# Regrouping of the x-side product matmuls across recurrence steps, with the matching start flag and input-difference timing

A Trainium2 kernel in Tile, reviewed for correctness before it was run.

## The reference

~~~python
import numpy as np
import jax
import jax.numpy as jnp
def _softmax(x, axis=-1):
    return jax.nn.softmax(x, axis=axis)
def _gelu(x):
    return jax.nn.gelu(x, approximate=True)
def _silu(x):
    return jax.nn.silu(x)
def _sigmoid(x):
    return jax.nn.sigmoid(x)
def _layernorm(x, axis=-1, eps=1e-05):
    m = jnp.mean(x, axis=axis, keepdims=True)
    v = jnp.var(x, axis=axis, keepdims=True)
    return (x - m) / jnp.sqrt(v + eps)
def _scatter_add(tgt, idx, src, axis=0):
    return tgt.at[idx].add(src)
def _segment_sum(src, seg, n):
    return jax.ops.segment_sum(src, seg, n)
kernel_name = 'mk_cond_resid_d1_seqx_r2_0a40cd'
def setup_inputs(seed: int=0):
    np.random.seed(seed)
    _w = jnp.asarray
    def _rec_inputs():
        import jax
        import jax.numpy as jnp
        _rk = jax.random.key(seed)
        x = -0.000125 + 0.9999 * jax.random.normal(jax.random.fold_in(_rk, 1), (8, 512, 512), jnp.float32)
        _lenS = 512 - jax.random.randint(jax.random.fold_in(_rk, 7), (8,), 0, max(1, 512 // 4) + 1, jnp.int32)
        _lenS2 = 512 - jax.random.randint(jax.random.fold_in(_rk, 8), (8,), 0, max(1, 512 // 4) + 1, jnp.int32)
        cond_1024 = -0.00493535 + 1.00056 * jax.random.normal(jax.random.fold_in(_rk, 11), (8, 512), jnp.float32)
        return (x, cond_1024)
    x, cond_1024 = _rec_inputs()
    def _L0_cond_setup():
        import jax, jax.numpy as jnp
        import numpy as np
        INPUT_DIM = 512
        LATENT_DIM = 512
        key = jax.random.key(seed)
        ks = jax.random.split(key, 8)
        B, T = (64, 256)
        concat_dim = INPUT_DIM + LATENT_DIM
        s = lambda fan_in: 1.0 / np.sqrt(fan_in)
        return {'x': jax.random.normal(ks[0], (B, T, INPUT_DIM), dtype=jnp.float32), 'h0': jax.random.normal(ks[1], (B, LATENT_DIM), dtype=jnp.float32), 'w_W': jax.random.uniform(ks[2], (concat_dim, 2 * LATENT_DIM), jnp.float32, -s(concat_dim), s(concat_dim)), 'w_b': jax.random.uniform(ks[3], (2 * LATENT_DIM,), jnp.float32, -s(concat_dim), s(concat_dim)), 'wx_W': jax.random.uniform(ks[4], (INPUT_DIM, LATENT_DIM), jnp.float32, -s(INPUT_DIM), s(INPUT_DIM)), 'wx_b': jax.random.uniform(ks[5], (LATENT_DIM,), jnp.float32, -s(INPUT_DIM), s(INPUT_DIM)), 'wh_W': jax.random.uniform(ks[6], (LATENT_DIM, LATENT_DIM), jnp.float32, -s(LATENT_DIM), s(LATENT_DIM)), 'wh_b': jax.random.uniform(ks[7], (LATENT_DIM,), jnp.float32, -s(LATENT_DIM), s(LATENT_DIM))}
    _L0_cond_all = _L0_cond_setup()
    _L0_cond_in = {k: v for k, v in _L0_cond_all.items() if k in ('w_W', 'w_b', 'wx_W', 'wx_b', 'wh_W', 'wh_b')}
    del _L0_cond_all
    return {'x': x, 'cond_1024': cond_1024, 'L0_cond_w_W': _L0_cond_in['w_W'], 'L0_cond_w_b': _L0_cond_in['w_b'], 'L0_cond_wx_W': _L0_cond_in['wx_W'], 'L0_cond_wx_b': _L0_cond_in['wx_b'], 'L0_cond_wh_W': _L0_cond_in['wh_W'], 'L0_cond_wh_b': _L0_cond_in['wh_b']}
def reference(x, cond_1024, L0_cond_w_W, L0_cond_w_b, L0_cond_wx_W, L0_cond_wx_b, L0_cond_wh_W, L0_cond_wh_b):
    import jax
    import jax.numpy as jnp
    def _L0_cond_ref(x, h0, w_W, w_b, wx_W, wx_b, wh_W, wh_b):
        import jax, jax.numpy as jnp
        import numpy as np
        INPUT_DIM = 512
        LATENT_DIM = 512
        xT = jnp.swapaxes(x, 0, 1)
        def step(h, x_t):
            fused = jax.nn.sigmoid(jnp.concatenate([x_t, h], axis=-1) @ w_W + w_b)
            hidden_state, output_state = jnp.split(fused, 2, axis=-1)
            memory_state = x_t @ wx_W + wx_b + hidden_state * (h @ wh_W + wh_b)
            h_new = output_state * h + (1.0 - output_state) * jnp.tanh(memory_state)
            return (h_new, h_new)
        _, hs = jax.lax.scan(step, h0, xT)
        return jnp.swapaxes(hs, 0, 1)
    x = x + _L0_cond_ref(x, cond_1024, L0_cond_w_W, L0_cond_w_b, L0_cond_wx_W, L0_cond_wx_b, L0_cond_wh_W, L0_cond_wh_b)
    return x
_drawn_inputs = setup_inputs
def setup_inputs(seed=0):
    import zlib
    import numpy as np
    out = dict(_drawn_inputs(seed))
    spreads = {}
    factors = {'L0_cond_w_b': 25.789, 'L0_cond_wx_b': 2.765, 'L0_cond_wh_b': 5.617}
    for name, (base, spread) in spreads.items():
        noise = np.random.default_rng([zlib.crc32(name.encode()), seed]).standard_normal(out[name].shape)
        drawn = base * np.exp(spread * noise) if base else spread * noise
        out[name] = jnp.asarray(drawn.astype(out[name].dtype))
    for name, factor in factors.items():
        out[name] = (out[name] * factor).astype(out[name].dtype)
    return out
~~~

## The kernel before

This version passed the check below.

~~~python
from contextlib import ExitStack
import concourse.bass as bass
import concourse.tile as tile
from concourse import mybir
from concourse._compat import with_exitstack
F32 = mybir.dt.float32
BF16 = mybir.dt.bfloat16
AF = mybir.ActivationFunctionType
ALU = mybir.AluOpType
PSUM = bass.MemoryType.PSUM
P = 128
NQ = 4
GS = 4
B = 8
HU = 64
DVE_FILL = 23
IDLE = 4
LAST = 4
SYNC = mybir.DependencyInfo(mybir.DependencyClass.Sync, mybir.DependencyReason.DATA)
ORDER = "A0 A1 A2 A3 D0 D1 D2 D3 H2 H3"
FIRST = "A0 x A1 x A2 x A3 D0 D1 D2 D3 H0 H1 H2 H3"
BANKS = {"A": 256, "D": 128, "H": 64}
HALF = 192
WIDE = 384
SUMS = ((2,), (2,), (2, 1), (2, 1), (1,), (1, 3), (3,), (3, 3))
Q01, Q23 = slice(0, 64), slice(64, 128)
COLS = slice(64, 448)
SC = slice(128, 512)
XP = {"A": slice(0, 256), "X": slice(256, 384), "D": slice(384, 512), "H": slice(512, 576)}
@with_exitstack
def tile_cond_rnn_residual(
    ctx: ExitStack,
    tc: tile.TileContext,
    x: bass.AP,
    xh: bass.AP,
    wx_d: bass.AP,
    wa_d: bass.AP,
    wd_d: bass.AP,
    wd3_d: bass.AP,
    bias_d: bass.AP,
    out: bass.AP,
    TC: int,
):
    nc = tc.nc
    NCH = x.shape[0]
    T = NCH * TC
    NG = T // GS
    const = ctx.enter_context(tc.tile_pool(name="const", bufs=1))
    xin_p = ctx.enter_context(tc.tile_pool(name="xin", bufs=4))
    out_p = ctx.enter_context(tc.tile_pool(name="outp", bufs=3))
    work = ctx.enter_context(tc.tile_pool(name="work", bufs=4))
    psum = ctx.enter_context(tc.tile_pool(name="psum", bufs=1, space=PSUM))
    xins = {}
    NX = NQ * TC * B // 2
    head = const.tile([P, NX + NQ * B], F32, name="head")
    nc.scalar.dma_start(out=head, in_=xh)
    hin = head[:, NX:].rearrange("p (k b) -> p k b", k=NQ)
    def load_x(c, half=slice(0, 2)):
        if c < NCH:
            if c not in xins:
                xins[c] = xin_p.tile([P, 2, NQ, TC * B // 2], F32, tag="xin", name=f"xin_{c}")
            nc.sync.dma_start(
                out=xins[c][:, half], in_=x[c].rearrange("p (e k n) -> p e k n", e=2, k=NQ)[:, half]
            )
    def x_of(c, k, t, n):
        e, t = divmod(t, TC // 2)
        if c == 0 and e == 0:
            first = head[:, :NX].rearrange("p (k n) -> p k n", k=NQ)
            return first[:, k, t * B : (t + n) * B]
        return xins[c][:, e, k, t * B : (t + n) * B]
    rows4 = const.tile([P, 512], F32, name="rows4")
    nc.vector.memset(rows4, 0.0)
    nc.scalar.dma_start(out=rows4[0:128:32], in_=bias_d)
    wx = const.tile([P, NQ, NQ, 384], F32, name="wx")
    for k in range(NQ):
        nc.sync.dma_start(out=wx[:, k], in_=wx_d[k])
    wa = const.tile([P, NQ, NQ, 256], F32, name="wa")
    for k in range(NQ):
        nc.sync.dma_start(out=wa[:, k], in_=wa_d[k])
    wd = const.tile([P, NQ, NQ, 128], F32, name="wd")
    nc.sync.dma_start(out=wd[:, :3], in_=wd_d)
    nc.sync.dma_start(out=wd[:, 3], in_=wd3_d)
    load_x(0, 1)
    def pair(n, name, rows, slots):
        return const.tile([P, 2, rows, slots], F32, name=name).rearrange("p c n s -> p n c s")
    NH = 2 * GS
    hT = [[pair(n, f"hT{n}{i}", 32, 3) for i in range(NH)] for n in "AB"]
    md0 = [[pair(n, f"md0{n}{i}", 32, m) for i in range(2)] for n, m in (("A", 2), ("B", 3))]
    md1 = [[pair(n, f"md1{n}{i}", 32, m) for i in range(2)] for n, m in (("A", 2), ("B", 3))]
    hd0 = [[pair(n, f"hd0{n}{i}", B, 3) for i in range(2)] for n in "AB"]
    zeros = const.tile([P, 512], F32, name="zeros")
    nc.vector.memset(zeros, 0.0)
    none = const.tile([P, 128], BF16, name="none")
    nc.vector.memset(none, 0.0)
    ones = const.tile([P, NQ, 32], F32, name="ones")
    nc.vector.memset(ones, 0.0)
    for j in range(NQ):
        nc.vector.memset(ones[32 * j : 32 * j + 1, j], 1.0)
    nc.scalar.activation(const.tile([P, 1], F32, name="table"), zeros[:, :1], AF.Sigmoid)
    for n, t_ in enumerate(hd0[0] + hd0[1] + md0[0] + md0[1] + hT[0] + hT[1] + md1[1]):
        (nc.vector if n < DVE_FILL else nc.gpsimd).memset(t_, 0.0)
    for t_ in md0[1]:
        nc.gpsimd.memset(t_[:, :, :, 1], 1.0)
    for t_ in hd0[0] + hd0[1]:
        nc.gpsimd.memset(t_[:, :, :, 1], -1.0)
    idle = const.tile([P, IDLE], F32, name="idle")
    tw = [const.tile([P, 2, 2, WIDE], F32, name=f"tw{n}") for n in range(4)]
    sx = [[const.tile([P, 2, GS * B], F32, name=f"sx{n}{q}") for q in range(2)] for n in range(4)]
    step_bias = const.tile([P, HALF], F32, name="stepbias")
    xs = [const.tile([P, 576], F32, name=f"xs{n}") for n in range(2)]
    u2 = const.tile([P, WIDE], F32, name="u2")
    u3 = const.tile([P, WIDE], F32, name="u3")
    both = const.tile([P, WIDE], F32, name="both")
    def state(hf, i, slot=2):
        s = i % GS
        return hT[hf][i % NH][:, B * s : B * s + B, :, slot]
    ctx.enter_context(tc.manual_schedule())
    banks = [
        {n: psum.tile([P, w], F32, name=f"{n}{q}") for n, w in BANKS.items()}
        for q in range(2)
    ]
    xps = [psum.tile([P, 512], F32, name=f"xp{q}") for q in range(2)]
    def mm(out_, lhsT, rhs, start=False):
        nc.tensor.matmul(
            out_, lhsT, rhs, start=start, stop=False, skip_group_check=True
        )
    for t_ in list(banks[0].values()) + list(banks[1].values()):
        mm(t_, none, none[:, :1].broadcast_to([P, t_.shape[1]]), start=True)
    def warm():
        mm(xps[1], zeros[:, :128], zeros)
    mm(xps[1], zeros[:, :128], zeros, start=True)
    warm()
    mm(xps[0], ones.rearrange("p j m -> p (j m)"), rows4, start=True)
    bias = const.tile([P, 512], F32, name="bias")
    nc.vector.tensor_copy(bias, xps[0])
    for t_ in xs:
        nc.gpsimd.memset(t_[:, :64], 0.0)
        nc.gpsimd.tensor_copy(t_[:, 64:128], bias[:, :64])
        nc.gpsimd.tensor_copy(t_[:, 512:], bias[:, 448:])
    for hf in range(2):
        for slot in (0, 2):
            nc.vector.tensor_copy(
                state(hf, 0, slot), hin[:, 2 * hf : 2 * hf + 2].rearrange("p c b -> p b c")
            )
    written = {}
    def act(key, out_, in_, func, **kw):
        inst = nc.scalar.activation(out_, in_, func, **kw).ins
        if key in written:
            tc.declare_no_dep(inst, written[key], reason="ordered through VectorE")
        written[key] = inst
        return inst
    def seed(g):
        nc.scalar.copy(xps[g % 2][:, COLS], bias[:, COLS])
    def prefill(g):
        c, t0 = divmod(g * GS, TC)
        for k in range(NQ):
            for j in range(NQ):
                mm(
                    xps[g % 2][32 * j : 32 * j + 32, 64:448],
                    x_of(c, k, t0, GS),
                    wx[:, k, j, :],
                )
            yield
    def prefill_two():
        yield from prefill(2)
        yield from prefill(3)
    def source(g, c0, c1):
        return xs[g % 2][:, c0:c1] if g else xps[0][:, c0 - 64 : c1 - 64]
    def spread(g, names):
        for n in names:
            skip = 64 if n == "A" and not g else 0
            nc.scalar.copy(banks[g % 2][n][:, skip:], source(g, XP[n].start + skip, XP[n].stop))
    def turn_x(g, e):
        c0 = XP["X"].start + 32 * e
        nc.vector.transpose(md1[e // 2][g % 2][:, :, e % 2, 1 + e // 2], source(g, c0, c0 + 32))
    def wx_of(kh, nh):
        return wx[:, 2 * kh : 2 * kh + 2, 2 * nh : 2 * nh + 2]
    def x_half(o, n, kh):
        return x_of(o // 2, slice(2 * kh, 2 * kh + 2), 8 * (o % 2) + GS * n, GS)
    def weight_sum(n, k=slice(0, 2), j=slice(0, 2)):
        a, b = [
            (wx_of(0, 1), wx_of(0, 0)),
            (wx_of(1, 1), tw[0]),
            (wx_of(1, 1), wx_of(0, 1)),
            (wx_of(1, 0), tw[1]),
        ][n]
        at = (slice(0, P), k, j)
        nc.vector.tensor_tensor(tw[n][at], a[at], b[at], ALU.subtract)
    def x_sum(o, n):
        t_ = [q[o % 2] for q in sx]
        a, b, op = [
            (x_half(o, 1, 0), x_half(o, 1, 1), ALU.add),
            (t_[0], x_half(o, 0, 0), ALU.subtract),
            (x_half(o, 0, 0), x_half(o, 1, 0), ALU.subtract),
            (x_half(o, 0, 1), t_[1], ALU.subtract),
        ][n]
        nc.gpsimd.tensor_tensor(t_[n], a, b, op)
    def products(o):
        t_ = [q[o % 2] for q in sx]
        p1 = (0, x_half(o, 0, 0), wx_of(0, 0))
        p2 = (0, x_half(o, 0, 1), wx_of(1, 0))
        p3 = (0, t_[3], wx_of(1, 1))
        p4 = (1, x_half(o, 1, 1), tw[3])
        p6 = (0, t_[1], tw[1])
        p7 = (1, t_[2], tw[2])
        def pair(left, right, k, c0=0, c1=WIDE):
            for j in range(NQ):
                bank, lhs, rhs = left if j < 2 else right
                mm(
                    xps[bank][32 * j : 32 * j + 32, COLS.start + c0 : COLS.start + c1],
                    lhs[:, k],
                    rhs[:, k, j % 2, c0:c1],
                    start=right is p7 and k == 0 and j >= 2,
                )
        def shared(k):
            for j in range(NQ):
                c0 = HALF * (1 - j // 2)
                mm(
                    xps[j // 2][32 * j : 32 * j + 32, COLS.start : COLS.start + HALF],
                    t_[0][:, k],
                    tw[0][:, k, j % 2, c0 : c0 + HALF],
                )
        pair(p1, p7, 0)
        yield
        pair(p1, p7, 1)
        yield
        pair(p2, p6, 0)
        yield
        pair(p2, p6, 1)
        yield
        pair(p4, p3, 0, 0, 288)
        yield
        pair(p4, p3, 0, 288)
        shared(0)
        yield
        shared(1)
        pair(p4, p3, 1, 0, 96)
        yield
        pair(p4, p3, 1, 96)
        yield
    def take(it, n=None):
        while n is None or n > 0:
            if next(it, it) is it:
                return
            n = None if n is None else n - 1
    def x_side():
        for o in range(2, NG // 2):
            yield from products(o)
    seed(1)
    take(prefill(0))
    warm()
    later = x_side()
    first = {1: prefill(1), 2: prefill_two()}
    weight_sum(0)
    spread(0, "HDA")
    for e in range(NQ):
        turn_x(0, e)
    pool_done = {}
    summed = []
    for i in range(T):
        g, s = divmod(i, GS)
        c, t = divmod(i, TC)
        ps = banks[g % 2]
        if t == 0 and c > 0:
            load_x(c + 3)
        if t == 0:
            ot = out_p.tile([P, TC, NQ, B], F32, tag="ot", name=f"ot_{c}")
        for n in (ORDER if i else FIRST).split():
            if n == "x":
                take(first[1], 1)
                continue
            bank, k = n[0], int(n[1])
            hs = hT[k // 2][i % NH][:, :, k % 2, 2]
            to, w_ = {
                "A": (ps["A"], wa) if k < 2 else (ps["A"][:, 64:], wa[:, :, :, 64:]),
                "D": (ps["D"], wd),
                "H": (ps["H"], wa[:, :, :, :64]),
            }[bank]
            if bank == "A" and i == 0:
                to, w_ = xps[0][:, :HALF], wa[:, :, :, 64:]
            for j in range(NQ):
                mm(to[32 * j : 32 * j + 32, :], hs, w_[:, k, j])
        if 1 <= i < 4:
            take(first[2], 2 if i == 3 else 3)
        else:
            take(later if i else first[1], 1)
        rows = slice(B * s, B * s + B)
        def scan(c_, out_, d0, d1):
            return nc.vector.tensor_tensor_scan(
                *[t_[:, :, c_].rearrange("p n c s -> p (n c s)") for t_ in (out_, d0, d1)],
                0.0,
                ALU.mult,
                ALU.add,
            ).ins
        pa = ps["A"][:, HU:] if i else xps[0][:, :HALF]
        raw = {
            "h": (pa[:, :HU], ps["H"]),
            "z": (pa[:, HU : 2 * HU], ps["D"][:, :HU]),
            "r": (pa[:, 2 * HU :], ps["D"][:, HU:]),
        }
        def turned(n, hf):
            t_ = work.tile([P, 2, 32], F32, tag=f"t{n}{hf}", name=f"t{n}{hf}_{i}")
            inst = nc.vector.transpose(t_.rearrange("p c n -> p (c n)"), raw[n][hf]).ins
            return t_[:, :, rows], inst
        r_done = [None, None]
        h_done = [None, None]
        def turn_r(hf):
            tr, _ = turned("r", hf)
            r_done[hf] = act(
                ("r", hf, g % 2, s),
                md0[hf][g % 2][:, rows, :, 1 + hf].rearrange("p n c -> p c n"),
                tr,
                AF.Sigmoid,
            )
        def turn_h(hf):
            inst = nc.vector.transpose(
                md1[hf][g % 2][:, :, :, hf].rearrange("p n c -> p c n"), raw["h"][hf]
            ).ins
            h_done[hf] = inst
            if hf == 0 and i + 1 - NH in pool_done:
                tc.add_manual_dep(inst, pool_done[i + 1 - NH].name, SYNC)
        def turn_z(hf):
            tz, _ = turned("z", hf)
            inst = nc.vector.memset(idle[:, IDLE - 2 + hf : IDLE - 1 + hf], 0.0).ins
            tc.add_manual_dep(inst, h_done[hf].name, SYNC)
            act(
                ("zc", hf, i % 2),
                hd0[hf][i % 2][:, :, :, 2].rearrange("p n c -> p c n"),
                tz,
                AF.Sigmoid,
                scale=-1.0,
            )
        def turn_part():
            nc.vector.transpose(md1[1][g % 2][:, :, :, 0].rearrange("p n c -> p c n"), ps["A"][:, :HU])
        ms = [
            work.tile([P, 2, B, 2 + hf], F32, tag=f"m{hf}", name=f"m{hf}_{i}").rearrange("p c n s -> p n c s")
            for hf in range(2)
        ]
        def memory(hf, q):
            c_ = slice(q, q + 1)
            scan(c_, ms[hf], md0[hf][g % 2][:, rows], md1[hf][g % 2][:, rows])
            act(("n", hf, q, i % NH), state(hf, i, 1)[:, :, c_], ms[hf][:, :, c_, 1 + hf], AF.Tanh)
        def update(hf, q):
            s1 = (i + 1) % GS
            new = hT[hf][(i + 1) % NH][:, B * s1 : B * s1 + B]
            return scan(slice(q, q + 1), new, hd0[hf][i % 2], hT[hf][i % NH][:, rows])
        turn_r(0)
        turn_h(0)
        turn_z(0)
        memory(0, 0)
        memory(0, 1)
        if i:
            turn_part()
        turn_r(1)
        update(0, 0)
        turn_h(1)
        turn_z(1)
        if i == 0:
            seed(2)
        memory(1, 0)
        update(0, 1)
        if i == T - 1:
            nc.gpsimd.tensor_tensor(
                ot[:, t, :2, :].rearrange("p c n -> p n c"),
                x_of(c, slice(0, 2), t, 1).rearrange("p c n -> p n c"),
                state(0, T),
                ALU.add,
            )
        memory(1, 1)
        update(1, 0)
        update(1, 1)
        for hf in range(2):
            act(("h", hf, (i + 1) % NH), state(hf, i + 1, 0), state(hf, i + 1), AF.Copy)
        if i < 3:
            load_x(i + 1)
        o, u = divmod(i, 2 * GS)
        nxt, two = o + 1 < NG // 2, o + 2 < NG // 2
        if i == 0:
            nc.scalar.copy(xs[1][:, SC], xps[1][:, COLS])
            spread(1, "H")
            turn_x(1, 0)
        add_ = nc.vector.tensor_tensor
        if u == 3 and o and nxt:
            add_(xs[0][Q23, SC], xps[0][Q23, COLS], both[Q23], ALU.add)
        elif u == 7 and two:
            nc.vector.tensor_copy(xs[0][Q01, SC], xps[0][Q01, COLS])
        elif u == 0 and o and nxt:
            add_(u3[Q23], xps[1][Q23, COLS], u2[Q23], ALU.add)
        ahead = 2 * o + (1 if u < 3 else 2 if u < 7 else 3)
        if ahead < NG:
            turn_x(ahead, (u + 1) % GS)
        lo = slice(COLS.start, COLS.start + HALF)
        if u == 0:
            spread(2 * o + 1, "D")
            if o and nxt:
                nc.scalar.copy(xps[0][Q01, lo], step_bias[Q01])
                nc.scalar.copy(xps[1][Q23, lo], step_bias[Q23])
        elif u == 1:
            spread(2 * o + 1, "A")
            if o == 0:
                seed(3)
        elif u == 2:
            if o == 0:
                nc.scalar.copy(xs[0][:, SC], xps[0][:, COLS])
            elif nxt:
                nc.scalar.copy(both[Q23, HALF:], xps[0][Q01, lo])
                nc.vector.tensor_copy(both[Q23, :HALF], xps[1][Q23, lo])
            if two:
                nc.scalar.copy(xps[0][Q01, COLS], bias[Q01, COLS])
        elif u == 3:
            if o == 0:
                nc.scalar.copy(xs[1][:, SC], xps[1][:, COLS])
            if two:
                x_sum(o + 2, 2)
        elif u == 4 and nxt:
            if o:
                add_(xs[1][Q01, SC], xps[1][Q01, COLS], u3[Q23], ALU.add)
            spread(2 * o + 2, "A")
            if two:
                x_sum(o + 2, 0)
        elif u == 5 and nxt:
            if o:
                add_(xs[1][Q23, SC], u3[Q23], both[Q23], ALU.add)
            if two:
                nc.scalar.copy(xps[0][Q23, COLS], xps[0][Q01, COLS])
                x_sum(o + 2, 1)
            spread(2 * o + 2, "D")
        elif u == 6 and nxt:
            spread(2 * o + 2, "H")
            if two:
                nc.vector.memset(xps[1][Q01, COLS], 0.0)
                x_sum(o + 2, 3)
        elif u == 7 and nxt:
            if two:
                nc.scalar.copy(u2[Q23], xps[0][Q23, COLS])
            spread(2 * o + 3, "H")
        if i < len(SUMS):
            for n in SUMS[i]:
                weight_sum(n, *divmod(summed.count(n), 2))
                summed.append(n)
        if i == 4:
            for to, c_ in ((Q01, slice(256, 448)), (Q23, slice(64, 256))):
                nc.vector.tensor_tensor(step_bias[to], bias[Q23, c_], bias[Q01, c_], ALU.subtract)
        for n in range(IDLE - 2):
            nc.vector.memset(idle[:, n : n + 1], 0.0)
        def add(hf, engine):
            return engine.tensor_tensor(
                ot[:, t, 2 * hf : 2 * hf + 2, :].rearrange("p c n -> p n c"),
                x_of(c, slice(2 * hf, 2 * hf + 2), t, 1).rearrange("p c n -> p n c"),
                state(hf, i + 1),
                ALU.add,
            ).ins
        def store(t0):
            n = NQ * B
            nc.sync.dma_start(
                out=out[c][:, n * t0 : n * (t + 1)],
                in_=ot[:, t0 : t + 1].rearrange("p t k b -> p (t k b)"),
            )
        if i == T - 1:
            add(1, nc.vector)
            store(TC - LAST)
            continue
        for hf in (1, 0):
            pool_done[i + 1] = add(hf, nc.gpsimd)
        if c == NCH - 1:
            if t == TC - LAST - 1:
                store(0)
        elif t == TC - 1:
            store(0)
            xins.pop(c)
_OUTS = [((8, 512, 512), "float32")]
def kernel(**inputs):
    import numpy as _np
    import concourse.bacc as _bacc
    import concourse.tile as _tile
    from concourse import mybir as _mybir
    from concourse.bass_utils import run_bass_kernel_spmd as _run
    f = {k: _np.ascontiguousarray(v) for k, v in inputs.items()}
    x = f["x"]
    Bn, T, D = x.shape
    TC = 16
    NCH = T // TC
    c_ = _np.ascontiguousarray
    def units(a):
        a = a.reshape((4, 4, 32) + a.shape[1:])
        a = _np.moveaxis(a, 1, 2)
        return a.reshape((128, 4) + a.shape[3:])
    w, wxm, whm = f["L0_cond_w_W"], f["L0_cond_wx_W"], f["L0_cond_wh_W"]
    wb_, wxb, whb = f["L0_cond_w_b"], f["L0_cond_wx_b"], f["L0_cond_wh_b"]
    def quads(a):
        return a.reshape(-1, 4, 128)
    def cat(*parts):
        return _np.concatenate([quads(a)[:, :, u] for a, u in parts], 2)
    half_a, half_b, both = slice(0, 64), slice(64, 128), slice(0, 128)
    r, z = w[:, :512], w[:, 512:]
    def chunks(a):
        return c_(units(a).swapaxes(0, 1))
    wx_d = chunks(cat((z[:D], half_a), (r[:D], half_a), (wxm, both), (z[:D], half_b), (r[:D], half_b)))
    wa_d = chunks(cat((whm, half_b), (whm, half_a), (z[D:], half_a), (r[D:], half_a)))
    wd = units(cat((z[D:], half_b), (r[D:], half_b)))
    wd_d, wd3_d = c_(wd[:, :3]), c_(wd[:, 3])
    rb, zb = wb_[:512], wb_[512:]
    bias_d = c_(
        cat((whb, half_a), (zb, half_a), (rb, half_a), (wxb, both), (zb, half_b), (rb, half_b), (whb, half_b))[0]
    )
    xd = units(_np.moveaxis(x, 2, 0))
    xd = xd.reshape(128, 4, Bn, NCH, 2, TC // 2).transpose(3, 0, 4, 1, 5, 2)
    xd = c_(xd).reshape(NCH, 128, 4 * TC * Bn)
    h0 = units(f["cond_1024"].T).reshape(128, 4 * Bn)
    xh_d = c_(_np.concatenate([xd[0, :, : 2 * TC * Bn], h0], 1))
    nc = _bacc.Bacc("TRN2", target_bir_lowering=False, num_devices=1)
    arrays, args = {}, []
    for name, a in (
        ("x", xd), ("xh", xh_d), ("wx", wx_d), ("wa", wa_d), ("wd", wd_d), ("wd3", wd3_d), ("bias", bias_d),
    ):
        arrays[f"in_{name}_dram"] = a
        args.append(
            nc.dram_tensor(f"in_{name}_dram", a.shape, _mybir.dt.from_np(a.dtype), kind="ExternalInput").ap()
        )
    args.append(nc.dram_tensor("out_0_dram", xd.shape, _mybir.dt.float32, kind="ExternalOutput").ap())
    with _tile.TileContext(nc) as tc:
        tile_cond_rnn_residual(tc, *args, TC)
    o = _run(nc, [arrays], core_ids=[0]).results[0]["out_0_dram"]
    o = o.reshape(NCH, 4, 32, TC, 4, Bn).transpose(5, 0, 3, 1, 4, 2)
    return c_(o).reshape(Bn, T, D)
~~~

## The change

The x-side products for the next pair of groups are cut into pieces of more even size, so that each recurrence step carries about the same TensorE filler. The first 128 columns of `p1` and `p7` move one step earlier, into the step that finishes the previous products. `x_sum(o + 2, 2)` moves from u == 3 to u == 2 to feed them. Only the first piece of `p7` carries `start`, and the first generated product set skips one yield so that the eight-step cadence holds.

~~~diff
--- before.py
+++ after.py
@@ -209,9 +209,9 @@
                 mm(
                     xps[bank][32 * j : 32 * j + 32, COLS.start + c0 : COLS.start + c1],
                     lhs[:, k],
                     rhs[:, k, j % 2, c0:c1],
-                    start=right is p7 and k == 0 and j >= 2,
+                    start=right is p7 and k == 0 and c0 == 0 and j >= 2,
                 )
         def shared(k):
             for j in range(NQ):
                 c0 = HALF * (1 - j // 2)
@@ -219,26 +219,30 @@
                     xps[j // 2][32 * j : 32 * j + 32, COLS.start : COLS.start + HALF],
                     t_[0][:, k],
                     tw[0][:, k, j % 2, c0 : c0 + HALF],
                 )
-        pair(p1, p7, 0)
-        yield
-        pair(p1, p7, 1)
+        pair(p1, p7, 0, 0, 128)
+        if o > 2:
+            yield
+        pair(p1, p7, 0, 128)
+        pair(p1, p7, 1, 0, 64)
+        yield
+        pair(p1, p7, 1, 64)
         yield
         pair(p2, p6, 0)
         yield
         pair(p2, p6, 1)
         yield
-        pair(p4, p3, 0, 0, 288)
-        yield
-        pair(p4, p3, 0, 288)
+        pair(p4, p3, 0, 0, 320)
+        yield
+        pair(p4, p3, 0, 320)
         shared(0)
+        pair(p4, p3, 1, 0, 64)
         yield
         shared(1)
-        pair(p4, p3, 1, 0, 96)
-        yield
-        pair(p4, p3, 1, 96)
-        yield
+        pair(p4, p3, 1, 64, 192)
+        yield
+        pair(p4, p3, 1, 192)
     def take(it, n=None):
         while n is None or n > 0:
             if next(it, it) is it:
                 return
@@ -406,12 +410,13 @@
                 nc.scalar.copy(both[Q23, HALF:], xps[0][Q01, lo])
                 nc.vector.tensor_copy(both[Q23, :HALF], xps[1][Q23, lo])
             if two:
                 nc.scalar.copy(xps[0][Q01, COLS], bias[Q01, COLS])
+                if o:
+                    x_sum(o + 2, 2)
         elif u == 3:
             if o == 0:
                 nc.scalar.copy(xs[1][:, SC], xps[1][:, COLS])
-            if two:
                 x_sum(o + 2, 2)
         elif u == 4 and nxt:
             if o:
                 add_(xs[1][Q01, SC], xps[1][Q01, COLS], u3[Q23], ALU.add)
~~~

## The check

The check is the build for the chip, then a run in the instruction-level simulator with its race detector on. The run must end, and the outputs must be finite and agree with the reference within bounds. The ways it can end:

A. it passes
B. a data race: two accesses to the same memory (SBUF, PSUM or DRAM) that nothing orders, a PSUM bank conflict among them
C. a semaphore race: a wait that different increments can meet, or an increment or clear that is not ordered with a wait and can change what the wait sees
D. deadlock or hang: instructions wait on each other for ever, whether the build finds the cycle, the simulator stops, or the run times out
E. NaN or inf turns up in an output or on the way
F. wrong values: finite, but they differ from the reference by more than the check allows
G. a read of memory that was never written or still holds another tile's data, or an access out of bounds
H. the build refuses the kernel: no space, an operand or instruction that the hardware rules do not allow, or a check of the builder such as low-precision accumulation
I. the chip stops the program with an error

## The review, before the run

**Cadence.** `later` is first advanced at i = 4.
- For `products(2)` the guard `if o > 2` drops the first yield. Seven yields cover i = 4..10.
- At i = 11 its tail `pair(p4, p3, 1, 192)` runs on into `products(3)` and stops after `pair(p1, p7, 0, 0, 128)`.
- Every later set has eight yields, so phases stay fixed. For set m, counted in octets:
  - u3 to u7 of octet m-2: first `p1/p7` piece; rest of k=0 plus k=1 0:64; k=1 64:384; `p2/p6` k=0; `p2/p6` k=1.
  - u0 to u3 of octet m-1: `p4/p3` 0:320; 320:384 with `shared(0)` and k=1 0:64; `shared(1)` with 64:192; 192:384.
- Set 63 ends at u3 of octet 62. `take` returns on exhaustion.

**Coverage.** `p1/p7` k=0 is 0:128 and 128:384; k=1 is 0:64 and 64:384. `p4/p3` k=0 is 0:320 and 320:384; k=1 is 0:64, 64:192 and 192:384. No column is missed or added twice. Order within each accumulator is unchanged, so rounding is too.

**`xps[0][Q01]`.** At u2, `shared(1)` is emitted before the copy into `both[Q23, HALF:]`. The bias seed follows on the same ScalarE queue. The new early `p1` is at u3 and overlaps the seed's region, so Tile orders it. `p1` ends at u5, before the u5 copy into `xps[0][Q23]`. `p2` ends at u7, before the read into `xs[0][Q01]`.

**`xps[1][Q23]`: the least trusted place.** `p7` now starts at u3. Its old contents are read at u0 (`u3`) and at u2 (`both[Q23, :HALF]`), both earlier in program order. The u2 read covers columns 64:256, which overlaps the new write to 64:192, so the WAR edge exists.

The start flag is now limited to `c0 == 0`. The Trainium skill's PSUM page says that such a matmul clears the written-bits of the whole 2 KiB bank on the quadrants it writes. The j=2 and j=3 matmuls therefore clear quadrants 2 and 3. The later k=0 piece into PSUM columns 192:448 finds clear bits and overwrites. k=1 finds set bits and adds. A second start would have damaged the first piece, and the new condition prevents it. A simulator that cleared only the written columns would leave stale sums here; that is the residual doubt.

**`xps[0][Q23]` and `xps[1][Q01]`.** `p3` and `p4` finish at u3. The DVE reads are at u3 and u4, after the matmuls in program order. The new `p1/p7` piece lies in the other quadrants of those banks, the kind of sharing that already occurred at u4. The memset of `xps[1][Q01]` at u6 comes after the u4 read and before `p4` at u0.

**`sx[2]`.** For o ≥ 1, `x_sum(o + 2, 2)` is emitted at u2 under `two`, one step before use. For o = 0 it stays at u3, before i = 4. The buffer alternates by `o % 2`; its previous reader finished thirteen steps earlier. The x chunk comes from `load_x(c + 3)` or the first three loads, well ahead. At octet 61 `two` still holds, so set 63 gets both seed and sum.

**Weight sums.** `tw[2]` receives its four pieces at i = 0..3, before i = 4. `tw[1]` is complete at i = 5 for use at i = 6. `tw[3]` is complete at i = 7 for use at i = 8.

**`shared`.** `step_bias` is seeded at u0. The two halves run at u1 and u2 and are read at u2. This is unchanged.

**Deadlock and semaphores.** Every new wait points backwards in program order: PE on ScalarE's u2 seed, Pool's u2 `x_sum` and DVE's u2 copy. No cycle is possible. The `declare_no_dep` pairs concern ScalarE writes of gates and state, which do not move. Pool adds keep their manual dependency.

**Build.** The pieces are 64 to 384 fp32 columns inside one bank and start at 32-row tiles. No allocation changes.

Chances: A 92%, B 2%, C 0.5%, D 1%, E 0.5%, F 3%, G 0.5%, H 0.4%, I 0.1%.

Forecast: A.

## The result

The version passed the check. It also gave the right result on a Trainium2 chip.

## An earlier try

An earlier version of this change read memory that it had not written, or went out of bounds:

~~~text
RuntimeError: Attempt to read data for sbuf tensor sx21_172 (id: 54) accessed memory that's uninitialized
~~~

From that version to this one:

~~~diff
--- before.py
+++ after.py
@@ -411,10 +411,11 @@
                 nc.vector.tensor_copy(both[Q23, :HALF], xps[1][Q23, lo])
             if two:
                 nc.scalar.copy(xps[0][Q01, COLS], bias[Q01, COLS])
+                if o:
+                    x_sum(o + 2, 2)
         elif u == 3:
             if o == 0:
                 nc.scalar.copy(xs[1][:, SC], xps[1][:, COLS])
-            if two:
                 x_sum(o + 2, 2)
         elif u == 4 and nxt:
             if o:
~~~

## Which parts matter

Each of these was run through the same check:

- the change without its part at lines 213 to 213 (from `start=right is p7 and k == 0 and j >= 2,`) of the kernel before: gave wrong values ("output 0 (8, 512, 512): relative error 2.852e-02 (under 2e-2 is asked for); farthest at (1, 110, 316): 0.06213405728340149 for -0.42933201789855957")

## Why

**The start flag.** `pair(p1, p7, 0, 0, 128)` and `pair(p1, p7, 0, 128)` both run with k == 0 and `right is p7`. For j = 2 and 3 they write quadrants 2 and 3 of `xps[1]`: PSUM columns 64:192, then 192:448. With `c0 == 0` in the condition, only the first piece carries `start`.

The Trainium skill's PSUM page says a first matmul clears the written-bits over the whole 2 KiB bank on its quadrants, leaving the data. So the second piece finds clear bits at 192:448, although it has no `start`, and overwrites the sums left there. The k=1 pieces then add everywhere.

The run without this part decides the point: "relative error 2.852e-02 (under 2e-2 is asked for)". There the second `start` clears the bits that the first piece set at 64:192. The k=1 pieces overwrite those columns, so the k=0 share of `p7` is lost in 128 of 384 columns. `p7` is read only through `u3`, which goes to `xs[1]`, the odd groups. The farthest element is at time 110, in group 110 // 4 = 27, which is odd. This agrees but is weaker evidence, since the recurrence spreads errors.

The same run shows that the clear reaches beyond the written columns. A clear of 192:448 alone would have left the first piece intact.

**`sx[2]`.** Inside a trip, `take(later if i else first[1], 1)` comes before the `x_sum` calls at the bottom. `products(2)` has seven yields, consumed at i = 4..10. At i = 11 `take` finishes that set and goes straight on to the first piece of `products(3)`, which reads `t_[2]`, here `sx[2][1]`.

In the earlier try, `x_sum(3, 2)` was emitted at o = 1, u = 3, later in that same trip i = 11. Program order therefore had the read first, and the tool named `sx21_172` as uninitialized. Now `if o:` under u == 2 emits it at i = 10. Set 2 still starts at i = 4, so its difference may stay at u == 3 with o == 0, which is i = 3.

The uninitialized read showed only the first miss. By the same order, the first piece of each later set would have read the difference of two sets before, finite but wrong (not run).

**`xps[1][Q23]` reused one step sooner.** After the first generated set, `p7` now starts at u = 3. Its last readers are `add_(u3[Q23], xps[1][Q23, COLS], u2[Q23], ALU.add)` at u = 0 and `nc.vector.tensor_copy(both[Q23, :HALF], xps[1][Q23, lo])` at u = 2. Both come earlier in program order and overlap columns 64:192, so Tile makes the matmul wait. The last `shared(1)` is emitted at u = 2 before that copy. Starting a step sooner still would put `p7` ahead of the copy (not run).

**`xps[0][Q01]`.** The seed `nc.scalar.copy(xps[0][Q01, COLS], bias[Q01, COLS])` is at u = 2, before `p1` at u = 3. `p1` ends at u = 5 ahead of the copy into `xps[0][Q23]`.

**The guard `if o > 2`.** It makes the first set do its first two portions in one trip. With the yield kept for all sets, `shared(1)` of set 2 would come at i = 11, after the reads into `both` at i = 10 (not run).

**Not settled.** The guard and the regrouped column ranges were not left out separately. No timing is shown, so nothing says whether the steps became more even.

## On a chip

A simulator pass alone would leave open whether silicon clears and sets the written-bits as the simulator does, which the split `p7` depends on; the Trainium skill's PSUM page gives the bank-by-quadrant rule as measured on trn2. This version also gave the right result on a Trainium2 chip. The variant with two starts was shown only in the check.

## The review in hindsight

The forecast was right. The deciding step was "A second start would have damaged the first piece, and the new condition prevents it", and the run without that part bears it out. The review also rightly called `xps[1][Q23]` the least trusted place.

It left as residual doubt a simulator that "cleared only the written columns". That worry was well formed: the 192:448 piece would then have added to old sums. The pass and the failing variant together close it.

On `sx[2]` it found the write "one step before use", which is correct. It did not say that `take` stands above `x_sum` within a trip. That order is why u == 3 would have been too late for every set after the first; the earlier try showed it for set 3.

## What to carry to other kernels

When an accumulating matmul is split by columns and several pieces are unfinished at once in one bank and quadrant, check that no piece after the first issued there carries `start`. On trn2 a later start clears the bits of the pieces before it, and the next matmul onto their columns overwrites their sums without an error. When a consumer moves one trip earlier, check whether its producers must move too, and compare their places inside the loop body: a write at the bottom of a trip is too late for a read at the top of that same trip. Check the first trips separately, because a generator with a shorter first round shifts which trip reads what.
